# A change to a kernel

A Trainium2 kernel in raw Bass. Each change is traced through the code before it is run; then its result is given, and at the end why.

## The inputs

The reference program's inputs, by name, type and shape:

~~~text
x: float32 [12500, 48]
src: int32 [200000]
dst: int32 [200000]
edge_attr_32: float32 [200000, 32]
edge_attr_48: float32 [200000, 48]
L0_gnn_W1: float32 [128, 128]
L0_gnn_b1: float32 [128]
L0_gnn_W2: float32 [128, 48]
L0_gnn_b2: float32 [48]
L1_gnn_eps: float32 [1]
~~~

## The kernel

This version passes the check below. Parts that the changes do not touch are left out, as marked.

~~~python
from contextlib import ExitStack
import concourse.bass as bass
from concourse import mybir
F32 = mybir.dt.float32
BF16 = mybir.dt.bfloat16
I32 = mybir.dt.int32
U32 = mybir.dt.uint32
ALU = mybir.AluOpType
ACT = mybir.ActivationFunctionType
AX = mybir.AxisListType
N = 12500
D = 48
# ... lines 13 to 15 left out
P = 128
TILES = 4
GE = P * TILES
UNROLL = 4
WIN = 48
GROUPS = -(-E // GE)
ITERS = -(-GROUPS // UNROLL)
LAST = GROUPS - 1 - (ITERS - 1) * UNROLL
SLOTS = ITERS * UNROLL
EPAD = SLOTS * GE
HALVES = SLOTS // 2
CHUNKS = 10
CN = N // CHUNKS
CB = 10
# ... lines 30 to 37 stand in the diff
NORM_EPS = 1e-5
SHARES = (range(0, CHUNKS // 2), range(CHUNKS // 2, CHUNKS))
ROUND = 1.5 * 2 ** 23
assert CHUNKS * NP * CB == N and NP <= P and ACCW >= N and ITERS <= P and CB * D <= GE and WIN + D + DE == P
assert UNROLL * GE + SLOTS * TILES + TROWS // P * D <= ACCW
def build(nc, x, xT, src_tiles, dst_tiles, dst_groups, e32, e48, w1, w2, b1, b2, eps, ident, iota, center, normed, src_rows, src_columns, places,
          earlier, spare, out):
    ctx = ExitStack()
    with ctx:
        def sb(name, shape, dt=F32):
            return ctx.enter_context(nc.sbuf_tensor(name, shape, dt))
        def pb(name, shape, dt=F32):
            return ctx.enter_context(nc.psum_tensor(name, shape, dt))
# ... lines 51 to 54 left out
        x1_dram = nc.dram_tensor("x1_dram", (N, D), F32, kind="Internal").ap()
        table = [nc.dram_tensor(f"table{n}_dram", (TROWS, D), F32, kind="Internal").ap() for n in range(2)]
# ... lines 57 to 63 left out
        res_scale = sb("res_scale", [P, 1])
# ... lines 65 to 67 left out
        ones = sb("ones", [ITERS, P])
        low = sb("low", [ITERS, UNROLL])
        high = sb("high", [ITERS, UNROLL])
        base = sb("base", [ITERS, UNROLL])
        wide = sb("wide", [ITERS, UNROLL])
        normed_sb = sb("normed_sb", [ITERS, 1])
        late = sb("late", [ITERS, UNROLL])
        spread = sb("spread", [ITERS, ITERS, UNROLL])
# ... lines 76 to 83 left out
        w_edge = sb("w_edge", [P, UNROLL, H])
        edgeT = sb("edgeT", [P, 2, GE])
        hT = sb("hT", [H, 2, GE])
        pre1 = sb("pre1", [P, 2, TILES, D])
        msg = sb("msg", [P, 2, TILES, D])
        first_rows = sb("first_rows", [NP, 3, P], I32)
        src_row = sb("src_row", [NP, 2, P], I32)
        row_place = sb("row_place", [NP, P])
        places_sb = sb("places_sb", [NP, CHUNKS])
        at_place = sb("at_place", [NP, 2, CHUNKS, P], BF16)
        src_col = sb("src_col", [P, PAIRS], I32)
# ... lines 95 to 101 stand in the diff
        dst_g = acc[1][0:ITERS, 0:UNROLL * GE].bitcast(I32)
# ... lines 103 to 115 stand in the diff
        earlier_sb = sb("earlier_sb", [P, P])
        spare_sb = sb("spare_sb", [P, 1])
        same = sb("same", [P, P])
        same_earlier = sb("same_earlier", [P, P])
        n_earlier = sb("n_earlier", [P, 1])
        to_spare = sb("to_spare", [P, 1])
        target = sb("target", [P, 1], U32)
        addend = sb("addend", [P, D])
        ps_t = [pb(f"ps_t{k}", [P, GE]) for k in range(2)]
        ps_h = [pb(f"ps_h{k}", [H, GE]) for k in range(2)]
# ... lines 126 to 132 stand in the diff
        s_dst_t = sem("s_dst_t")
        s_ident = sem("s_ident")
        s_normed = sem("s_normed")
        s_const = sem("s_const")
        s_set = sem("s_set")
        s_table = sem("s_table")
        s_spread = sem("s_spread")
        s_wide = sem("s_wide")
        s_windows = sem("s_windows")
        s_n_wide = sem("s_n_wide")
        s_known = sem("s_known")
# ... lines 144 to 147 left out
        s_x = sem("s_x")
# ... lines 149 to 151 left out
        def layer_sems(n):
            per_slot = {"idx": 2, "edges": 2, "window": UNROLL, "rows": UNROLL, "src_row": 2}
            counts = ("onehot", "awin", "stat", "trans", "edgeT", "pre", "h", "msgp", "sum", "msg", "seg", "acc",
                      "parts", "place", "places", "rest", "ten", "picked", "staged", "nodes", "resid", "square", "var", "std", "rstd", "norm")
            return {**{w: sems(f"s{n}_{w}", k) for w, k in per_slot.items()}, **{w: sem(f"s{n}_{w}") for w in counts}}
        def general_sems(n):
            counts = ("zeroed", "table", "idx", "edges", "dst", "rows", "trans", "edgeT", "pre", "h", "msgp", "sum",
                      "msg", "row", "same", "merged", "addend", "added", "step")
            return {w: sem(f"g{n}_{w}") for w in counts}
        S0, S1 = layer_sems(0), layer_sems(1)
        G0, G1 = general_sems(0), general_sems(1)
        block = ctx.enter_context(nc.Block())
        def wait_group(eng, s, i, u, back=0):
            if isinstance(i, int) and UNROLL * i + u - back < 0:
                return
            eng.wait_ge(s, i * UNROLL + (u - back + 1))
        def wait_count(eng, s, h, per, n):
            if isinstance(h, int) and per * h + n <= 0:
                return
            eng.wait_ge(s, h * per + n)
        def peeled(eng, body, count):
            body(0)
            with eng.Fori(1, count) as i:
                body(i)
        def layer(eng, body):
# ... lines 177 to 185 stand in the diff
            return range(LAST + 1 if last_iteration(i) else UNROLL)
        def first_iteration(i):
            return isinstance(i, int) and i == 0
        def last_iteration(i):
            return isinstance(i, int) and i == ITERS - 1
        def first_group(i, u):
            return first_iteration(i) and u == 0
        def last_group(i, u):
            return last_iteration(i) and u == LAST
        def by_width(eng, general, windowed):
            eng.wait_ge(s_known, 2)
            wide_groups = eng.value_load(n_wide_i[0:1, 0:1], min_val=0, max_val=SLOTS)
            with eng.If(wide_groups > 0):
# ... lines 199 to 214 stand in the diff
                sp.dma_start(idx[:, slot:slot + 2, :].rearrange("p g t -> p (g t)"),
                             src_tiles[:, bass.ds(i * (UNROLL * TILES) + h * 2 * TILES, 2 * TILES)]).then_inc(done, 16)
            def next_idx(S, gathered_in, i, h):
                for u in (2 * h, 2 * h + 1):
                    sp.wait_ge(S["rows"][u], gathered_in * (16 * gathered(S, u)) + 16 * gathered(S, u))
                load_idx(S["idx"][h], i, h, 2 * h)
            def load_e32(done, half, slot):
                sp.dma_start(edge[:, slot:slot + 2, :, 2 * D:P].rearrange("p g t f -> p (g t) f"),
                             e32[bass.ds(half, 1), :, :].rearrange("a p (t f) -> (a p) t f", f=DE)).then_inc(done, 16)
            def load_e48(done, half, slot):
                sp.dma_start(e48_sb[:, slot:slot + 2, :, :].rearrange("p g t f -> p (g t f)"),
                             e48[bass.ds(half, 1), :, :].rearrange("a p n -> (a p) n")).then_inc(done, 16)
            load_idx(S0["idx"][0], 0, 0, 0)
            sp.dma_start(dst_g, dst_groups).then_inc(s_dst_g, 16)
            load_idx(S0["idx"][1], 0, 1, 2)
            sp.dma_start(dst_t, dst_tiles).then_inc(s_dst_t, 16)
            def loads0(i, c):
                for u in groups_of(i):
                    if u % 2 == 0:
                        wait_group(sp, S0["trans"], i, u + 1, back=UNROLL)
# ... lines 235 to 237 left out
                    wait_group(sp, S0["awin"], i, u, back=UNROLL)
                    first = sp.value_load(base_row[0:1, bass.ds(i * UNROLL + u, 1)], min_val=0, max_val=N - WIN)
                    sp.dma_start(x_win[:, u, :], xT[:, bass.ds(first, WIN)]).then_inc(S0["window"][u], 16)
                if not last_iteration(i):
                    next_idx(S0, i, i + 1, 0)
                if c is not None:
                    store_chunk(sp, 0, c)
            def loads1(i, c):
                for h in range(2):
                    wait_group(sp, S1["sum"], i, 2 * h + 1, back=UNROLL)
                    load_e48(S1["edges"][h], i * 2 + h, 2 * h)
                    if not last_iteration(i):
                        sp.dma_start(src_row[:, h, :], src_rows[bass.ds(i * 2 + (h + 3), 1), :].to_broadcast([NP, P])).then_inc(S1["src_row"][h], 16)
                    if h == 0 and not first_iteration(i):
                        next_idx(S1, i - 1, i, 1)
                if first_iteration(i):
                    store_chunk(sp, 0, EARLY)
                if not last_iteration(i):
                    next_idx(S1, i, i + 1, 0)
# ... lines 257 to 266 stand in the diff
                loads_and_stores(loads0)
                sp.wait_ge(S0["trans"], GROUPS)
                load_idx(S1["idx"][0], 0, 0, 0)
                load_idx(S1["idx"][1], 0, 1, 2)
                loads1(0, None)
                loads_and_stores(loads1)
                store_chunk(sp, 1, EARLY)
                sp.wait_ge(s_x1, 16 * CHUNKS)
                sp.wait_ge(s_out, 16 * CHUNKS)
            def general_layer(G, n):
                def loads(h):
                    wait_count(sp, G["added"], h, 32 * TILES, 0)
                    sp.dma_start(idx[:, 0:2, :].rearrange("p g t -> p (g t)"),
                                 src_tiles[:, bass.ds(h * 2 * TILES, 2 * TILES)]).then_inc(G["idx"], 16)
                    (load_e48 if n else load_e32)(G["edges"], h, 0)
                sp.wait_ge(G["zeroed"], 1)
                sp.dma_start(table[n].rearrange("(p r) f -> p (r f)", p=P), zero_table).then_inc(G["table"], 16)
# ... lines 284 to 294 stand in the diff
                sp.wait_ge(s_x1, 16 * CHUNKS)
                general_layer(G1, 1)
                for c in range(CHUNKS):
                    store_chunk(sp, 1, c)
                sp.wait_ge(s_out, 16 * CHUNKS)
            by_width(sp, general, windowed)
        @block.gpsimd
        def _(pool):
            def gather(cols, rows_of, index, done):
                pool.indirect_dma_start(out=cols, out_offset=None, in_=rows_of,
                                        in_offset=bass.IndirectOffsetOnAxis(ap=index, axis=0)).then_inc(done, 16)
# ... lines 306 to 313 left out
            def windowed():
                def others(S, rows_of, read):
                    with pool.Fori(1, ITERS - 1) as i:
                        gathers(S, rows_of, read, i)
                    gathers(S, rows_of, read, ITERS - 1)
                others(S0, x, "trans")
                pool.wait_ge(s_x1, 16 * CHUNKS)
                gathers(S1, x1_dram, "sum", 0)
                others(S1, x1_dram, "sum")
            def general_layer(G, n):
                def steps(h):
                    for u in range(2):
# ... lines 326 to 332 left out
                        for t in range(TILES):
                            wait_count(pool, G["addend"], h, 2 * TILES, u * TILES + t + 1)
                            pool.sem_inc(s_passed, 1)
                            pool.indirect_dma_start(out=table[n], in_=addend[:, :], in_offset=None, compute_op=ALU.add,
                                                    out_offset=bass.IndirectOffsetOnAxis(ap=target[:, :], axis=0),
                                                    ).then_inc(G["added"], 16)
                pool.wait_ge(G["table"], 16)
                peeled(pool, steps, HALVES)
            def general():
# ... lines 342 to 344 left out
                pool.wait_ge(s_x1, 16 * CHUNKS)
# ... lines 346 to 348 left out
        def _(act):
            act.dma_start(ident_sb[:, :], ident).then_inc(s_ident, 16)
            act.dma_start(normed_sb[:, :], normed).then_inc(s_normed, 16)
            for dst, src in ((iota_sb[:, :], iota), (w1_dst[:, :], w1[0:D, :]), (w2_sb[:, :], w2), (b1_sb[:, :], b1),
                             (places_sb[:, :], places), (src_col[:, :], src_columns),
                             (first_rows[:, 0, :], src_rows[0:1, :].to_broadcast([NP, P])),
                             (first_rows[:, 1, :], src_rows[1:2, :].to_broadcast([NP, P])),
                             (first_rows[:, 2, :], src_rows[2:3, :].to_broadcast([NP, P])), (b2_sb[:, :], b2.to_broadcast([P, D])), (res_scale[:, :], eps.to_broadcast([P, 1])),
                             (center_sb[:, :], center), (w_full[:, :], w1), (earlier_sb[:, :], earlier), (spare_sb[:, :], spare)):
                act.dma_start(dst, src).then_inc(s_const, 16)
            for u in range(UNROLL):
                act.dma_start(w_edge[D:P, u, :], w1[D:P, :]).then_inc(s_const, 16)
            act.dma_start(acc[0][0:D, 0:N], xT).then_inc(s_xT, 16)
            act.wait_ge(s_const, 16 * N_CONST)
# ... lines 363 to 377 stand in the diff
                    wait_group(act, S0["pre"], i, u, back=2)
                    wait_group(act, S0["trans"], i, u)
                    nc.scalar.activation(edgeT[:, u % 2, :], ps_t[u % 2][:, :], ACT.Copy).then_inc(S0["edgeT"], 1)
                    if c is not None and u == 2:
                        squares_of_sums(0, S0, c)
                    if c is not None and u == 3:
                        deviations(S0, c)
                    wait_group(act, S0["pre"], i, u, back=UNROLL)
                    wait_group(act, S0["awin"], i, u)
                    nc.scalar.activation(w_edge[0:WIN, u, :], ps_a[:, :], ACT.Copy).then_inc(S0["stat"], 1)
                    wait_group(act, S0["msgp"], i, u, back=2)
                    wait_group(act, S0["pre"], i, u)
                    nc.scalar.activation(hT[:, u % 2, :], ps_h[u % 2][:, :], ACT.Relu, bias=b1_sb[:, :]).then_inc(S0["h"], 1)
                    norm_steps_after(0, S0, i, c, u)
            def steps1(i, c):
                for u in groups_of(i):
                    if c is not None and u == 3:
                        squares_of_sums(1, S1, c)
                    wait_group(act, S1["seg"], i, u, back=2)
                    wait_group(act, S1["sum"], i, u)
                    nc.scalar.activation(msg[:, u % 2, :, :], pre1[:, u % 2, :, :], ACT.Relu).then_inc(S1["msg"], 1)
                    norm_steps_after(1, S1, i, c, u)
                    if c is not None and u == 3:
                        deviations(S1, c)
# ... lines 402 to 418 stand in the diff
                    nc.scalar.activation(edgeT[:, 0, :], ps_t[0][:, :], ACT.Copy).then_inc(G0["edgeT"], 1)
                    wait_count(act, G0["pre"], h, 2, u + 1)
                    nc.scalar.activation(hT[:, 0, :], ps_h[0][:, :], ACT.Relu, bias=b1_sb[:, :]).then_inc(G0["h"], 1)
            def general_steps1(h):
                for u in range(2):
                    wait_count(act, G1["sum"], h, 2, u + 1)
                    nc.scalar.activation(msg[:, 0, :, :], pre1[:, 0, :, :], ACT.Relu).then_inc(G1["msg"], 1)
            def general():
                peeled(act, general_steps0, HALVES)
                norm(S0)
                peeled(act, general_steps1, HALVES)
                norm(S1)
# ... lines 431 to 435 left out
        def _(pe):
            pe.wait_ge(s_set, 1)
            pe.wait_ge(s_spread, 1)
            nc.tensor.matmul(ps_t[0][:, 0:SLOTS], lhsT=ones[:, :], rhs=spread[:, :, :].rearrange("p q c -> p (q c)"),
                             start=True, stop=True).then_inc(s_windows, 1)
            pe.wait_ge(s_wide, 1)
            nc.tensor.matmul(ps_t[1][:, 0:UNROLL], lhsT=ones[:, :], rhs=wide[:, :], start=True, stop=True).then_inc(s_n_wide, 1)
            pe.wait_ge(s_ident, 16)
            pe.wait_ge(s_const, 16 * N_CONST)
            def sum_messages(S, i, u, back):
                wait_group(pe, S["acc"], i, u, back=back + 1)
                wait_group(pe, S["msg"], i, u, back=back)
                v = (u - back) % UNROLL
                for t in range(TILES):
                    last = nc.tensor.matmul(ps_s[:, :], lhsT=msg[:, v % 2, t, :], rhs=edge[:, v, t, 0:WIN],
                                            start=(t == 0), stop=(t == TILES - 1))
                last.then_inc(S["seg"], 1)
            def output_layer(i, u, back):
# ... lines 454 to 456 left out
                for t in range(TILES):
                    last = nc.tensor.matmul(ps_m[:, t, :], lhsT=hT[:, v % 2, t * P:(t + 1) * P], rhs=w2_sb[:, :],
                                            start=True, stop=True)
                last.then_inc(S0["msgp"], 1)
            def steps0(i, c):
                for u in groups_of(i):
# ... lines 463 to 468 left out
                    for t in range(TILES):
                        last = nc.tensor.transpose(ps_t[u % 2][:, t * P:(t + 1) * P], edge[:, u, t, :], ident_sb[:, :])
                    last.then_inc(S0["trans"], 1)
                    nc.tensor.matmul(ps_a[:, :], lhsT=x_win[:, u, :], rhs=w1_dst[:, :], start=True, stop=True).then_inc(S0["awin"], 1)
                    if not first_group(i, u):
                        output_layer(i, u, 1)
                    wait_group(pe, S0["stat"], i, u)
                    wait_group(pe, S0["h"], i, u, back=2)
                    wait_group(pe, S0["edgeT"], i, u)
                    nc.tensor.matmul(ps_h[u % 2][:, :], lhsT=w_edge[:, u, :], rhs=edgeT[:, u % 2, :], start=True, stop=True).then_inc(S0["pre"], 1)
# ... lines 479 to 493 stand in the diff
                if 0 in chunks:
                    pe.wait_ge(S1["places"], q + 1)
                for c in chunks:
                    for part in range(PARTS):
                        last = nc.tensor.matmul(ps_picked[odd], lhsT=at_place[:, odd, c, :], rhs=x1_parts[:, c, part, :],
# ... lines 499 to 518 stand in the diff
                last_to_nodes(S1, 1)
            def merge_tiles(G, h, u):
                for t in range(TILES):
                    n = u * TILES + t
                    wait_count(pe, G["dst"], h, 2, u + 1)
                    wait_count(pe, G["same"], h, 2 * TILES, n)
                    nc.tensor.transpose(ps_row, dst_f[:, t:t + 1].to_broadcast([P, P]), ident_sb[:, :]).then_inc(G["row"], 1)
                    wait_count(pe, G["addend"], h, 2 * TILES, n)
                    wait_count(pe, G["msg"], h, 2, u + 1)
                    wait_count(pe, G["same"], h, 2 * TILES, n + 1)
                    nc.tensor.matmul(ps_merged, lhsT=same[:, :], rhs=msg[:, 0, t, :], start=True, stop=True).then_inc(G["merged"], 1)
            def general_steps0(h):
                for u in range(2):
                    pe.wait_ge(G0["edges"], h * 16 + 16)
                    wait_count(pe, G0["rows"], h, 64 * TILES, (u + 1) * 32 * TILES)
                    for t in range(TILES):
                        last = nc.tensor.transpose(ps_t[0][:, t * P:(t + 1) * P], edge[:, u, t, :], ident_sb[:, :])
                    last.then_inc(G0["trans"], 1)
# ... lines 537 to 539 left out
                    for t in range(TILES):
                        last = nc.tensor.matmul(ps_m[:, t, :], lhsT=hT[:, 0, t * P:(t + 1) * P], rhs=w2_sb[:, :], start=True, stop=True)
                    last.then_inc(G0["msgp"], 1)
# ... lines 543 to 552 left out
        def _(dve):
# ... lines 554 to 567 left out
            link(nc.vector.tensor_reduce(low[:, :], by_group, AX.X, ALU.min))
            link(nc.vector.tensor_scalar(base[:, :], low[:, :], float(N - WIN), None, ALU.min))
            dve.wait_ge(s_ident, 16)
            nc.vector.tensor_tensor(spread[:, :, :], ident_sb[0:ITERS, 0:ITERS].unsqueeze(2).to_broadcast([ITERS, ITERS, UNROLL]),
                                    base[:, :].unsqueeze(1).to_broadcast([ITERS, ITERS, UNROLL]), ALU.mult).then_inc(s_spread, 1)
            dve.wait_ge(s_normed, 16)
            nc.vector.tensor_scalar(late[:, :], base[:, :], normed_sb[:, :], None, ALU.is_lt)
            link(nc.vector.tensor_reduce(high[:, :], by_group, AX.X, ALU.max))
            link(nc.vector.tensor_tensor(high[:, :], high[:, :], base[:, :], ALU.subtract))
            nc.vector.scalar_tensor_tensor(wide[:, :], high[:, :], float(WIN), late[:, :], ALU.is_ge, ALU.max).then_inc(s_wide, 1)
            dve.wait_ge(s_windows, 1)
            nc.vector.tensor_copy(base_row[:, :], ps_t[0][0:1, 0:SLOTS]).then_inc(s_known, 1)
            dve.wait_ge(s_n_wide, 1)
            link(nc.vector.tensor_reduce(n_wide[:, :], ps_t[1][0:1, 0:UNROLL], AX.X, ALU.add))
            nc.vector.tensor_copy(n_wide_i[:, :], n_wide[:, :]).then_inc(s_known, 1)
            dve.wait_ge(s_dst_t, 16)
            link(nc.vector.tensor_tensor(rel[:, :, :], dst_t.rearrange("p (g t) -> p g t", t=TILES),
                                         ps_t[0][:, 0:SLOTS].unsqueeze(2).to_broadcast([P, SLOTS, TILES]), ALU.subtract))
            dve.wait_ge(s_const, 16 * N_CONST)
            link(nc.vector.tensor_scalar(res_scale[:, :], res_scale[:, :], 2.0, None, ALU.add))
            def onehot(S, i, u, ahead=0):
                wait_group(dve, S["seg"], i, u, back=UNROLL - ahead)
                for t in range(TILES):
                    last = nc.vector.tensor_scalar(edge[:, (u + ahead) % UNROLL, t, 0:WIN], iota_sb[:, :],
                                                   rel[:, bass.ds(i * UNROLL + u + ahead, 1), t], None, ALU.is_equal)
                last.then_inc(S["onehot"], 1)
            def accumulate(S, n, i, u, back):
                first = dve.value_load(base_row[0:1, bass.ds(i * UNROLL + (u - back), 1)], min_val=0, max_val=N - WIN)
                wait_group(dve, S["acc"], i, u, back=back + 1)
                wait_group(dve, S["seg"], i, u, back=back)
                nc.vector.tensor_tensor(acc[n][0:D, bass.ds(first, WIN)], acc[n][0:D, bass.ds(first, WIN)], ps_s[:, :], ALU.add).then_inc(S["acc"], 1)
            def add_b2(done, slot):
                nc.vector.tensor_tensor(msg[:, slot, :, :], ps_m[:, :, :], b2_sb[:, :].unsqueeze(1).to_broadcast([P, TILES, D]),
                                        ALU.add).then_inc(done, 1)
# ... lines 602 to 605 left out
            def steps0(i, c):
                nc.vector.tensor_copy(acc[1][0:D, bass.ds(i * P, P)], zeros[:, :])
                for u in groups_of(i):
# ... lines 609 to 613 left out
                    norm_steps(S0, c, u, in_psum, feats)
            def tenths(ins, place, done, count):
                nc.vector.tensor_scalar(place, ins, 1.0 / CB, 0.5 / CB - 0.5, ALU.mult, ALU.add).then_inc(done, 1)
                dve.wait_ge(done, count)
                nc.vector.tensor_scalar(place, place, ROUND, None, ALU.add).then_inc(done, 1)
                dve.wait_ge(done, count + 1)
            def find_rests():
                done = S1["rest"]
                tenths(src_col[:, :], col_place[:, :], done, 1)
                nc.vector.tensor_scalar(col_rest[:, :], col_place[:, :], -ROUND, -float(CB), ALU.add, ALU.mult).then_inc(done, 1)
                dve.wait_ge(done, 3)
                nc.vector.tensor_tensor(col_rest[:, :], col_rest[:, :], src_col[:, :], ALU.add).then_inc(done, 1)
                dve.wait_ge(done, 4)
            def find_places(q, odd, row):
                if not isinstance(q, int) or q >= 2:
                    dve.wait_ge(S1["ten"], q - 1)
                tenths(row, row_place[:, :], S1["place"], q * 2 + 1)
                nc.vector.tensor_tensor(at_place[:, odd, :, :], row_place[:, :].unsqueeze(1).to_broadcast([NP, CHUNKS, P]),
                                        places_sb[:, :].unsqueeze(2).to_broadcast([NP, CHUNKS, P]), ALU.is_equal).then_inc(S1["places"], 1)
            def select_rows(q, odd, u):
                dve.wait_ge(S1["ten"], q + 1)
                nc.vector.scalar_tensor_tensor(picked[:, :, :], iota_sb[:, 0:CB].unsqueeze(2).to_broadcast([P, CB, D]),
                                               col_rest[:, bass.ds(q, 1)], ps_picked[odd].rearrange("p (k f) -> p k f", f=D),
                                               ALU.is_equal, ALU.mult).then_inc(S1["picked"], 1)
                dve.wait_ge(S1["picked"], q * 2 + 1)
                nc.vector.tensor_reduce(edge[:, u, TILES - 1, D:2 * D], picked[:, :, :].rearrange("p k f -> p f k"), AX.X,
                                        ALU.add).then_inc(S1["picked"], 1)
            def steps1(i, c):
                for u in groups_of(i):
# ... lines 643 to 649 left out
                    if u % 2:
                        dve.wait_ge(S1["picked"], i * 4 + (2 * (u // 2) + 2))
                    wait_group(dve, S1["msg"], i, u, back=2)
                    dve.wait_ge(S1["edges"][u // 2], i * 16 + 16)
                    dve.wait_ge(S1["rows"][u], i * (16 * gathered(S1, u)) + 16 * gathered(S1, u))
                    nc.vector.tensor_tensor(pre1[:, u % 2, :, :], edge[:, u, :, D:2 * D], e48_sb[:, u, :, :], ALU.add).then_inc(S1["sum"], 1)
                    if not first_group(i, u):
                        accumulate(S1, 1, i, u, 1)
                    norm_steps(S1, c, u, in_resid, resid)
            def as_nodes(t):
                return t.rearrange("p c (k f) -> p (c k) f", f=D)
# ... lines 661 to 698 stand in the diff
                        split(c)
            def windowed():
                onehot(S0, 0, 0)
                dve.wait_ge(s_xT, 16)
                layer(dve, steps0)
# ... lines 704 to 713 stand in the diff
                layer(dve, steps1)
# ... lines 715 to 723 stand in the diff
                    count = [0]
                    def step(ins):
                        count[0] += 1
                        ins.then_inc(G["step"], 1)
                        wait_count(dve, G["step"], h, per_half[0], count[0])
                    for u in range(2):
                        dst_of = dst_t[:, bass.ds(h * (2 * TILES) + u * TILES, TILES)]
                        if n == 0:
                            step(nc.vector.tensor_scalar(dst_idx[:, :], dst_of, 0.0, None, ALU.add))
                        nc.vector.tensor_scalar(dst_f[:, :], dst_of, 0.0, None, ALU.add).then_inc(G["dst"], 1)
                        if n == 0:
                            wait_count(dve, G["msgp"], h, 2, u + 1)
                            add_b2(G["msg"], 0)
                        else:
                            dve.wait_ge(G["edges"], h * 16 + 16)
                            wait_count(dve, G["rows"], h, 32 * TILES, (u + 1) * 16 * TILES)
                            nc.vector.tensor_tensor(pre1[:, 0, :, :], edge[:, u, :, D:2 * D], e48_sb[:, u, :, :], ALU.add).then_inc(G["sum"], 1)
                        for t in range(TILES):
# ... lines 742 to 747 left out
                            step(nc.vector.tensor_reduce(n_earlier[:, :], same_earlier[:, :], AX.X, ALU.add))
                            step(nc.vector.tensor_tensor(to_spare[:, :], spare_sb[:, :], dst_f[:, t:t + 1], ALU.subtract))
                            step(nc.vector.scalar_tensor_tensor(to_spare[:, :], n_earlier[:, :], 0.0, to_spare[:, :], ALU.is_gt, ALU.mult))
                            wait_count(dve, G["added"], h, 32 * TILES, 16 * m)
                            step(nc.vector.tensor_tensor(target[:, :], to_spare[:, :], dst_f[:, t:t + 1], ALU.add))
                            wait_count(dve, G["merged"], h, 2 * TILES, m + 1)
                            nc.vector.tensor_copy(addend[:, :], ps_merged).then_inc(G["addend"], 1)
                    per_half[0] = count[0]
                def center(c):
                    r, f, m = one(resid, c), one(feats, c), one(mean, c)
                    if n == 0:
                        link(nc.vector.tensor_tensor(r, r, f, ALU.add))
                    else:
                        link(nc.vector.scalar_tensor_tensor(r, f, res_scale[0:NP, :], r, ALU.mult, ALU.add))
                    link(nc.vector.tensor_reduce(flat(m), as_nodes(r), AX.X, ALU.add))
                    link(nc.vector.tensor_scalar(m, m, 1.0 / D, None, ALU.mult))
                    nc.vector.tensor_tensor(as_nodes(r), as_nodes(r), over_features(m), ALU.subtract).then_inc(S["resid"], 1)
# ... lines 765 to 776 stand in the diff
                dve.wait_ge(s_xT, 16)
                general_layer(G0, S0, 0, link)
                dve.wait_ge(s_x1, 16 * CHUNKS)
                general_layer(G1, S1, 1, link)
            by_width(dve, general, windowed)
def kernel(**inputs):
    import numpy as np
    import concourse.bacc as bacc
    from concourse.bass_utils import run_bass_kernel_spmd
    x, src, dst = (np.asarray(inputs[k]) for k in ("x", "src", "dst"))
    e32, e48 = np.asarray(inputs["edge_attr_32"]), np.asarray(inputs["edge_attr_48"])
    def padded_rows(a, rows, fill):
        out = np.full((rows,) + a.shape[1:], fill, a.dtype)
        out[:a.shape[0]] = a
        return out
    def by_halves(a):
        f = a.shape[1]
        a = padded_rows(a, EPAD, 0).reshape(HALVES, 2, P, TILES * f)
        return np.ascontiguousarray(a.transpose(0, 2, 1, 3)).reshape(HALVES, P, 2 * TILES * f)
    def by_tiles(a, fill):
        a = padded_rows(a, EPAD, fill).reshape(SLOTS, P, TILES)
        return np.ascontiguousarray(a.transpose(1, 0, 2)).reshape(P, SLOTS * TILES)
    picked_src = np.ascontiguousarray(by_tiles(src, 0).reshape(P, PAIRS, 2, TILES)[:, :, 1, TILES - 1])
    arrays = {
        "x": padded_rows(x, XROWS, 0),
        "xT": np.ascontiguousarray(x.T),
        "src_tiles": by_tiles(src, 0).view(np.uint32),
        "dst_tiles": by_tiles(dst, N),
        "dst_groups": padded_rows(dst, EPAD, dst[-1]).reshape(ITERS, UNROLL * GE),
        "e32": by_halves(e32),
        "e48": by_halves(e48),
        "w1": np.asarray(inputs["L0_gnn_W1"]),
        "w2": np.asarray(inputs["L0_gnn_W2"]),
        "b1": np.asarray(inputs["L0_gnn_b1"]).reshape(H, 1),
        "b2": np.asarray(inputs["L0_gnn_b2"]).reshape(1, D),
        "eps": np.asarray(inputs["L1_gnn_eps"]).reshape(1, 1),
# ... lines 813 to 819 stand in the diff
        "earlier": np.tril(np.ones((P, P), np.float32), -1),
        "spare": (N + 1 + np.arange(P, dtype=np.float32)).reshape(P, 1),
    }
    nc = bacc.Bacc("TRN2", target_bir_lowering=False, num_devices=1)
    args = [nc.dram_tensor(k, a.shape, mybir.dt.from_np(a.dtype), kind="ExternalInput").ap() for k, a in arrays.items()]
    out = nc.dram_tensor("out", (N, D), F32, kind="ExternalOutput").ap()
    build(nc, *args, out)
    return run_bass_kernel_spmd(nc, [arrays], core_ids=[0]).results[0]["out"]
~~~

## The check

Each version is built for the chip and then run in the instruction-level simulator with its race detector on. The run must end, and the outputs must be finite and agree with the reference within bounds. A version can fail by a data race, a semaphore race, a deadlock, NaN or inf, wrong values, a read of memory that it has not written, or a refusal by the build. The simulator fills memory that was never written with NaN and refuses most reads of bytes that still belong to an earlier tile.

## Change 1, to the kernel above

~~~diff
--- before.py
+++ after.py
@@ -30,8 +30,10 @@
 NP = CN // CB
 PAIRS = SLOTS // 2
 PARTS = 3
+HB = CB // 2
+PIECES = 2 * CHUNKS
 EARLY = CHUNKS - 1
-NORM_ITER = ITERS - 1 - EARLY
+NORM_ITER = ITERS - 1 - 2 * EARLY
 ACCW = P * ITERS
 XROWS = N + 1
 TROWS = -(-(XROWS + P) // P) * P
@@ -95,7 +97,7 @@
         col_place = sb("col_place", [P, PAIRS])
         col_rest = sb("col_rest", [P, PAIRS])
         picked = sb("picked", [P, CB, D])
-        split_rest = sb("split_rest", [NP, 1, CB * D])
+        split_rest = sb("split_rest", [NP, 1, HB * D])
         acc = [sb("acc0", [P, ACCW]), sb("acc1", [P, ACCW])]
         x1_parts = (acc[0][0:NP, 0:N].rearrange("p (c n) -> p c n", c=CHUNKS)[:, :, 0:PARTS * CB * D // 2].bitcast(BF16)
                     .rearrange("p c (a n) -> p c a n", a=PARTS))
@@ -103,13 +105,13 @@
         dst_t = acc[1][:, UNROLL * GE:UNROLL * GE + SLOTS * TILES].bitcast(I32)
         zero_table = acc[1][:, UNROLL * GE + SLOTS * TILES:UNROLL * GE + SLOTS * TILES + TROWS // P * D]
         staged = sb("staged", [D, CN])
-        feats = sb("feats", [NP, CHUNKS, CB * D])
-        resid = sb("resid", [NP, CHUNKS, CB * D])
-        square = sb("square", [NP, 2, CB * D])
-        mean = sb("mean", [NP, CHUNKS, CB])
-        var = sb("var", [NP, CHUNKS, CB])
-        std = sb("std", [NP, CHUNKS, CB])
-        rstd = sb("rstd", [NP, CHUNKS, CB])
+        feats = sb("feats", [NP, PIECES, HB * D])
+        resid = sb("resid", [NP, PIECES, HB * D])
+        square = sb("square", [NP, 2, HB * D])
+        mean = sb("mean", [NP, PIECES, HB])
+        var = sb("var", [NP, PIECES, HB])
+        std = sb("std", [NP, PIECES, HB])
+        rstd = sb("rstd", [NP, PIECES, HB])
         dst_idx = sb("dst_idx", [P, TILES], U32)
         dst_f = sb("dst_f", [P, TILES])
         w_full = sb("w_full", [P, H])
@@ -126,7 +128,7 @@
         ps_a = pb("ps_a", [WIN, H])
         ps_m = pb("ps_m", [P, TILES, D])
         ps_s = pb("ps_s", [D, WIN])
-        ps_nodes = pb("ps_nodes", [P, GE])[0:NP, 0:CB * D]
+        ps_nodes = pb("ps_nodes", [P, GE])[0:NP, 0:CB * D].rearrange("p (h n) -> p h n", h=2)
         ps_picked = [ps[:, 0:CB * D] for ps in ps_h]
         ps_row, ps_merged = ps_t[1][:, 0:P], ps_h[1][:, 0:D]
         s_dst_g = sem("s_dst_g")
@@ -177,9 +179,12 @@
             body(0, None)
             with eng.Fori(1, NORM_ITER) as i:
                 body(i, None)
-            with eng.Fori(NORM_ITER, ITERS - 1) as i:
-                body(i, i - NORM_ITER)
+            with eng.Fori(0, EARLY) as c:
+                for h in range(2):
+                    body(c * 2 + (NORM_ITER + h), (c, h))
             body(ITERS - 1, None)
+        def number(piece, after=0):
+            return piece[0] * 2 + (piece[1] + after)
         def gathered(S, u):
             return TILES - 1 if S is S1 and u % 2 else TILES
         def groups_of(i):
@@ -199,16 +204,18 @@
                 general()
             with eng.Else():
                 windowed()
-        def one(t, c):
-            return t[:, bass.ds(c, 1)]
+        def one(t, piece):
+            return t[:, bass.ds(number(piece), 1)]
+        def chunks_of(nodes):
+            return nodes.rearrange("p (c h) n -> p c (h n)", h=2)
         def by_chunk(sums):
             return sums[0:D, 0:N].rearrange("d (c n) -> d c n", c=CHUNKS)
         def by_node(dram):
             return dram.rearrange("(c p k) f -> p c (k f)", c=CHUNKS, p=NP)
         def store_chunk(sp, n, c):
             S, dram, nodes, done = ((S0, x1_dram, feats, s_x1), (S1, out, resid, s_out))[n]
-            sp.wait_ge(S["norm"], c + 1)
-            sp.dma_start(one(by_node(dram), c), one(nodes, c)).then_inc(done, 16)
+            sp.wait_ge(S["norm"], number((c, 1), 1))
+            sp.dma_start(by_node(dram)[:, bass.ds(c, 1)], chunks_of(nodes)[:, bass.ds(c, 1)]).then_inc(done, 16)
         @block.sync
         def _(sp):
             def load_idx(done, i, h, slot):
@@ -257,10 +264,11 @@
                 if c is not None:
                     store_chunk(sp, 1, c)
             def loads_and_stores(loads):
-                with sp.Fori(1, NORM_ITER + 1) as i:
+                with sp.Fori(1, NORM_ITER + 2) as i:
                     loads(i, None)
-                with sp.Fori(NORM_ITER + 1, ITERS - 1) as i:
-                    loads(i, i - (NORM_ITER + 1))
+                with sp.Fori(0, EARLY - 1) as c:
+                    loads(c * 2 + (NORM_ITER + 2), c)
+                    loads(c * 2 + (NORM_ITER + 3), None)
                 loads(ITERS - 1, EARLY - 1)
             def windowed():
                 loads0(0, None)
@@ -284,11 +292,11 @@
                 peeled(sp, loads, HALVES)
                 sp.wait_ge(G["added"], 16 * TILES * SLOTS)
                 sp.wait_ge(G["table"], 16)
-                sp.dma_start(resid[:, :, :], by_node(table[n][0:N, :])).then_inc(G["table"], 16)
+                sp.dma_start(chunks_of(resid), by_node(table[n][0:N, :])).then_inc(G["table"], 16)
             def general():
                 for u in range(UNROLL):
                     sp.wait_ge(S0["rows"][u], 16 * TILES)
-                sp.dma_start(feats[:, :, :], by_node(x[0:N, :])).then_inc(s_x, 16)
+                sp.dma_start(chunks_of(feats), by_node(x[0:N, :])).then_inc(s_x, 16)
                 general_layer(G0, 0)
                 for c in range(CHUNKS):
                     store_chunk(sp, 0, c)
@@ -363,15 +371,15 @@
             def squares(S, slot, centred):
                 nc.scalar.activation(square[:, slot:slot + 1, :], centred, ACT.Square).then_inc(S["square"], 1)
             def deviations(S, c):
-                act.wait_ge(S["var"], c + 1)
+                act.wait_ge(S["var"], number(c, 1))
                 nc.scalar.activation(one(std, c), one(var, c), ACT.Sqrt, bias=norm_eps[0:NP, :], scale=1.0 / D).then_inc(S["std"], 1)
             def squares_of_sums(n, S, c):
-                act.wait_ge(S["resid" if n else "nodes"], c + 1)
-                squares(S, 0, one(resid, c) if n else ps_nodes.unsqueeze(1))
+                act.wait_ge(S["resid" if n else "nodes"], number(c, 1))
+                squares(S, c[1], one(resid, c) if n else ps_nodes[:, c[1]:c[1] + 1, :])
             def norm_steps_after(n, S, i, c, u):
-                if c is not None and u == 0:
+                if c is not None and c[1] == 0 and u == 0:
                     act.wait_ge(S["acc"], i * UNROLL)
-                    nc.scalar.activation(staged[:, :].unsqueeze(1), by_chunk(acc[n])[:, bass.ds(c, 1), :],
+                    nc.scalar.activation(staged[:, :].unsqueeze(1), by_chunk(acc[n])[:, bass.ds(c[0], 1), :],
                                          ACT.Copy).then_inc(S["staged"], 1)
             def steps0(i, c):
                 for u in groups_of(i):
@@ -402,17 +410,19 @@
             def windowed():
                 for n, S, steps in ((0, S0, steps0), (1, S1, steps1)):
                     layer(act, steps)
-                    squares_of_sums(n, S, EARLY)
-                    deviations(S, EARLY)
+                    for h in range(2):
+                        squares_of_sums(n, S, (EARLY, h))
+                    for h in range(2):
+                        deviations(S, (EARLY, h))
             def norm(S):
-                for c in range(CHUNKS + 1):
-                    if c < CHUNKS:
-                        if c >= 2:
-                            act.wait_ge(S["var"], c - 1)
-                        act.wait_ge(S["resid"], c + 1)
-                        squares(S, c % 2, one(resid, c))
-                    if c >= 1:
-                        deviations(S, c - 1)
+                for m in range(PIECES + 1):
+                    if m < PIECES:
+                        if m >= 2:
+                            act.wait_ge(S["var"], m - 1)
+                        act.wait_ge(S["resid"], m + 1)
+                        squares(S, m % 2, one(resid, divmod(m, 2)))
+                    if m >= 1:
+                        deviations(S, divmod(m - 1, 2))
             def general_steps0(h):
                 for u in range(2):
                     wait_count(act, G0["trans"], h, 2, u + 1)
@@ -479,15 +489,15 @@
                     if not first_group(i, u):
                         sum_messages(S0, i, u, 1)
                     if c is not None and u == 1:
-                        pe.wait_ge(S0["staged"], c + 1)
-                        to_nodes(S0, staged[:, :])
+                        pe.wait_ge(S0["staged"], c[0] + 1)
+                        to_nodes(S0, staged[:, :], c[1])
             def steps1(i, c):
                 for u in groups_of(i):
                     wait_group(pe, S1["onehot"], i, u)
                     sum_messages(S1, i, u, 0)
                     if c is not None and u == 1:
-                        pe.wait_ge(S1["staged"], c + 1)
-                        to_nodes(S1, staged[:, :])
+                        pe.wait_ge(S1["staged"], c[0] + 1)
+                        to_nodes(S1, staged[:, :], c[1])
                     if not last_iteration(i):
                         pick_rows(i * 2 + (u // 2 + 2), u // 2, SHARES[u % 2])
             def pick_rows(q, odd, chunks):
@@ -499,20 +509,22 @@
                                                 start=(c == 0 and part == 0), stop=(c == CHUNKS - 1 and part == PARTS - 1))
                 if CHUNKS - 1 in chunks:
                     last.then_inc(S1["ten"], 1)
-            def to_nodes(S, sums):
-                for k in range(CB):
-                    last = nc.tensor.matmul(ps_nodes[:, k * D:(k + 1) * D], lhsT=sums[:, k:k + (NP - 1) * CB + 1:CB],
+            def to_nodes(S, sums, h):
+                for k in range(HB):
+                    first = h * HB + k
+                    last = nc.tensor.matmul(ps_nodes[:, h, k * D:(k + 1) * D], lhsT=sums[:, first:first + (NP - 1) * CB + 1:CB],
                                             rhs=center_sb[:, :], start=True, stop=True)
                 last.then_inc(S["nodes"], 1)
             def last_to_nodes(S, n):
                 pe.wait_ge(S["acc"], GROUPS)
-                to_nodes(S, acc[n][0:D, EARLY * CN:N])
+                for h in range(2):
+                    to_nodes(S, acc[n][0:D, EARLY * CN:N], h)
             def windowed():
                 layer(pe, steps0)
                 output_layer(ITERS - 1, LAST + 1, 1)
                 sum_messages(S0, ITERS - 1, LAST + 1, 1)
                 last_to_nodes(S0, 0)
-                pe.wait_ge(S0["parts"], 4 * CHUNKS)
+                pe.wait_ge(S0["parts"], 4 * PIECES)
                 pick_rows(0, 0, range(CHUNKS))
                 pick_rows(1, 1, range(CHUNKS))
                 layer(pe, steps1)
@@ -661,38 +673,39 @@
             def flat(t):
                 return t.rearrange("p c k -> p (c k)")
             def over_features(t):
-                return flat(t).unsqueeze(2).to_broadcast([NP, CB, D])
+                return flat(t).unsqueeze(2).to_broadcast([NP, HB, D])
             def add_residual(S, c):
-                dve.wait_ge(S["nodes"], c + 1)
-                nc.vector.scalar_tensor_tensor(one(resid, c), one(feats, c), res_scale[0:NP, :], ps_nodes.unsqueeze(1),
+                dve.wait_ge(S["nodes"], number(c, 1))
+                nc.vector.scalar_tensor_tensor(one(resid, c), one(feats, c), res_scale[0:NP, :], ps_nodes[:, c[1]:c[1] + 1, :],
                                                ALU.mult, ALU.add).then_inc(S["resid"], 1)
-            def sum_squares(S, c, slot):
-                dve.wait_ge(S["square"], c + 1)
-                nc.vector.tensor_reduce(flat(one(var, c)), as_nodes(square[:, slot:slot + 1, :]), AX.X, ALU.add).then_inc(S["var"], 1)
+            def sum_squares(S, c):
+                dve.wait_ge(S["square"], number(c, 1))
+                nc.vector.tensor_reduce(flat(one(var, c)), as_nodes(square[:, c[1]:c[1] + 1, :]), AX.X, ALU.add).then_inc(S["var"], 1)
             def divide(S, c, centred, nodes):
-                dve.wait_ge(S["std"], c + 1)
+                dve.wait_ge(S["std"], number(c, 1))
                 nc.vector.reciprocal(one(rstd, c), one(std, c)).then_inc(S["rstd"], 1)
-                dve.wait_ge(S["rstd"], c + 1)
+                dve.wait_ge(S["rstd"], number(c, 1))
                 nc.vector.tensor_tensor(as_nodes(one(nodes, c)), centred, over_features(one(rstd, c)), ALU.mult).then_inc(S["norm"], 1)
             def in_psum(c):
-                return ps_nodes.rearrange("p (k f) -> p k f", f=D)
+                return as_nodes(ps_nodes[:, c[1]:c[1] + 1, :])
             def in_resid(c):
                 return as_nodes(one(resid, c))
             def split(c):
-                x1, parts, rest, done = one(feats, c), one(x1_parts, c), split_rest[:, :, :], S0["parts"]
-                dve.wait_ge(S0["norm"], c + 1)
-                nc.vector.tensor_scalar(parts[:, :, 0, :], x1, 0.0, None, ALU.add).then_inc(done, 1)
-                dve.wait_ge(done, c * 4 + 1)
-                nc.vector.tensor_tensor(rest, x1, parts[:, :, 0, :], ALU.subtract).then_inc(done, 1)
-                dve.wait_ge(done, c * 4 + 2)
-                nc.vector.tensor_scalar(parts[:, :, 1, :], rest, 0.0, None, ALU.add).then_inc(done, 1)
-                dve.wait_ge(done, c * 4 + 3)
-                nc.vector.tensor_tensor(parts[:, :, 2, :], rest, parts[:, :, 1, :], ALU.subtract).then_inc(done, 1)
+                x1, rest, done = one(feats, c), split_rest[:, :, :], S0["parts"]
+                part = [x1_parts[:, bass.ds(c[0], 1), a, c[1] * HB * D:(c[1] + 1) * HB * D] for a in range(PARTS)]
+                dve.wait_ge(S0["norm"], number(c, 1))
+                nc.vector.tensor_scalar(part[0], x1, 0.0, None, ALU.add).then_inc(done, 1)
+                dve.wait_ge(done, number(c) * 4 + 1)
+                nc.vector.tensor_tensor(rest, x1, part[0], ALU.subtract).then_inc(done, 1)
+                dve.wait_ge(done, number(c) * 4 + 2)
+                nc.vector.tensor_scalar(part[1], rest, 0.0, None, ALU.add).then_inc(done, 1)
+                dve.wait_ge(done, number(c) * 4 + 3)
+                nc.vector.tensor_tensor(part[2], rest, part[1], ALU.subtract).then_inc(done, 1)
             def norm_steps(S, c, u, centred, nodes):
                 if c is not None and u == 2 and S is S1:
                     add_residual(S, c)
                 if c is not None and u == (2 if S is S0 else 3):
-                    sum_squares(S, c, 0)
+                    sum_squares(S, c)
                 if c is not None and u == 3:
                     divide(S, c, centred(c), nodes)
                     if nodes is feats:
@@ -704,10 +717,13 @@
                 offset_messages(ITERS - 1, LAST + 1, 1)
                 accumulate(S0, 0, ITERS - 1, LAST + 1, 1)
                 onehot(S1, 0, 0)
-                sum_squares(S0, EARLY, 0)
-                divide(S0, EARLY, in_psum(EARLY), feats)
+                for h in range(2):
+                    sum_squares(S0, (EARLY, h))
+                for h in range(2):
+                    divide(S0, (EARLY, h), in_psum((EARLY, h)), feats)
                 find_places(0, 0, first_rows[:, 0, :])
-                split(EARLY)
+                for h in range(2):
+                    split((EARLY, h))
                 find_places(1, 1, first_rows[:, 1, :])
                 find_rests()
                 find_places(2, 0, first_rows[:, 2, :])
@@ -715,9 +731,12 @@
                 accumulate(S1, 1, ITERS - 1, LAST + 1, 1)
                 dve.wait_ge(S1["ten"], PAIRS)
                 dve.wait_ge(S1["places"], PAIRS + 1)
-                add_residual(S1, EARLY)
-                sum_squares(S1, EARLY, 0)
-                divide(S1, EARLY, in_resid(EARLY), resid)
+                for h in range(2):
+                    add_residual(S1, (EARLY, h))
+                for h in range(2):
+                    sum_squares(S1, (EARLY, h))
+                for h in range(2):
+                    divide(S1, (EARLY, h), in_resid((EARLY, h)), resid)
             def general_layer(G, S, n, link):
                 per_half = [0]
                 def steps(h):
@@ -765,12 +784,13 @@
                 nc.vector.memset(zero_table, 0.0).then_inc(G["zeroed"], 1)
                 peeled(dve, steps, HALVES)
                 dve.wait_ge(G["table"], 32)
-                for c in range(CHUNKS + 1):
-                    if c < CHUNKS:
-                        center(c)
-                        sum_squares(S, c, c % 2)
-                    if c >= 1:
-                        divide(S, c - 1, in_resid(c - 1), resid if n else feats)
+                for m in range(PIECES + 1):
+                    if m < PIECES:
+                        center(divmod(m, 2))
+                        sum_squares(S, divmod(m, 2))
+                    if m >= 1:
+                        last = divmod(m - 1, 2)
+                        divide(S, last, in_resid(last), resid if n else feats)
             def general():
                 link = linked(s_general)
                 dve.wait_ge(s_x, 16)
@@ -813,7 +833,7 @@
         "ident": np.eye(P, dtype=np.float32),
         "iota": np.tile(np.arange(WIN, dtype=np.float32), (P, 1)),
         "center": (np.eye(D) - 1.0 / D).astype(np.float32),
-        "normed": (np.clip(np.arange(ITERS) - NORM_ITER + 1, 0, EARLY) * np.float32(CN)).astype(np.float32).reshape(ITERS, 1),
+        "normed": (np.clip((np.arange(ITERS) - NORM_ITER) // 2 + 1, 0, EARLY) * np.float32(CN)).astype(np.float32).reshape(ITERS, 1),
         "src_rows": padded_rows(np.ascontiguousarray(picked_src.T), PAIRS + 1, 0),
         "src_columns": picked_src,
         "places": (ROUND + NP * np.arange(CHUNKS) + np.arange(NP)[:, None]).astype(np.float32),
~~~

### Trace

1. The hunks in order.
 - Constants: HB=5, PIECES=20, NORM_ITER moves from ITERS-1-9 to ITERS-1-18.
 - split_rest becomes [NP,1,240]. feats and resid become [NP,20,240]; square [NP,2,240]; mean, var, std and rstd [NP,20,5].
 - ps_nodes is viewed as [NP,2,240], still one `pb` of 2 KiB per partition.
 - layer: the loop over c runs two bodies per trip, with piece (c,h). `number` is added.
 - one, chunks_of and store_chunk count pieces; the sync loops are regrouped; the general DMAs use chunks_of.
 - ACT: square slot c[1]; staged is copied only at h==0; the tail does two pieces.
 - PE: to_nodes takes h and runs five matmuls into one half; last_to_nodes does both halves; the parts wait becomes 4*PIECES.
 - DVE: piece counts, part slices, both halves in the tails, general loop over 20 pieces.
 - Host: normed steps once per two iterations.

2. Do the loops cover each iteration once? ACCW=P*ITERS>=N gives ITERS>=98, so NORM_ITER>=79. With ITERS=98, `body(0)`, 1..78, then c=0 gives 79 and 80, c=8 gives 95 and 96, then 97. Sync: 1..80 with None, c=0 gives 81 and 82, c=7 gives 95 and 96, then 97 with chunk 8. Chunk 0 is stored in trip 81 on norm>=2, reached in trip 80. Chunk 8 needs norm>=18, reached in 96. EARLY needs 20, supplied by the DVE tail. The counts meet.

3. Is a chunk final when staged is copied? At i=79 ACT waits acc>=316, so all earlier groups are in. `normed` there is (0)//2+1=1, times 1250; at 80 it is still 1, at 81 it is 2, at 95 it is 9. Any later window below that limit sets `late` and takes the general branch. The limit matches `by_chunk(acc[n])[:, bass.ds(c[0], 1), :]`.

4. staged is now read twice. In trip 80 PE waits staged>=c[0]+1, already true, and reads the other five columns. The overwrite for c=1 in trip 81 follows ACT's `squares_of_sums` in trip 80 (layer 0: nodes>=2; layer 1: resid>=2, which DVE gives after nodes>=2). Ordered.

5. With no staged copy at h==1, what holds PE off ps_nodes while trip 79 still reads it? Layer 0: before to_nodes at u==1, `sum_messages(S0, i, u, 1)` waits acc with back=2, that is acc>=4i=320. The accumulate in steps0 stands among omitted lines; the printed tail call uses back 1, so count 320 would be produced in trip 80 after trip 79's divide on DVE. Layer 1: sum_messages with back=0 waits acc>=4i+1=321, produced by `accumulate(S1, 1, i, u, 1)` at u=1 of trip 80, after trip 79's add_residual. Within a trip, ACT reads first, then square, var, std and DVE's divide form a chain. The steady-state bank handover is closed by these waits.

6. Node layout: half h, column k reads `first = h*HB + k`, step CB. So piece (c,h), partition p, k is node c*1250+p*10+h*5+k. `chunks_of` joins (h n) to 480 columns, the same as `by_node`. The general DMA writes the same view. Agreement holds.

7. split: `part[a]` is [NP,1,240] at c[1]*240; both halves fill the 480 columns that pick_rows reads. Counts: piece m waits 4m+1, 4m+2, 4m+3; total 80=4*PIECES. The next split writes rest only after done>=4m+1, which includes the preceding fourth instruction. Does split((EARLY,0)) overwrite acc[0] while PE still reads EARLY*CN:N for half 1? DVE first executes sum_squares for (EARLY,1), waiting square>=20, which follows nodes>=20. Closed.

8. square slots: piece (c,h) rewrites slot h of (c-1,h), whose sum_squares preceded its var and deviation, which ACT waited for. The general loop waits var>=m-1 before slot m%2 is reused. Those reuses are ordered. Tail deadlock? ACT does squares 0,1 then deviations 0,1; DVE does sums 0,1 then divides 0,1. Layer 1 adds add_residual 0,1 first. Every wait has an earlier producer.

9. The tail on PSUM, layer 0. PE, after acc>=GROUPS, runs `for h in range(2): to_nodes(S, acc[n][0:D, EARLY * CN:N], h)`. Five matmuls fill half 0 and the last increments nodes to 19. With no wait between, five more fill half 1 and raise nodes to 20. ACT's `squares_of_sums(n, S, (EARLY, 0))` waits `number(c, 1)` = 18+1 = 19, then reads `ps_nodes[:, 0:1, :]`. So ACT reads columns 0..239 while PE writes columns 240..479. Are these different banks? 480 fp32 is 1920 bytes, inside one `pb("ps_nodes", [P, GE])` of 512 fp32, exactly one 2 KiB bank; both use partitions 0..124, the same quadrants. The Trainium skill's PSUM page says a TensorE write and a ScalarE or VectorE read in one bank and quadrant collide even at disjoint columns, and must be guarded by semaphore.

10. Does anything else separate them? ACT's next wait for 20 comes after the first read. PE's h=1 matmuls wait on nothing from ACT. Before the change one increment followed all ten matmuls, so the reader met a quiet bank. In steady state the halves come in different trips, as step 5 shows. Only the tail puts them back to back.

11. Layer 1 repeats it: `add_residual(S1, (EARLY, 0))` waits nodes>=19 and DVE reads half 0 while PE fills half 1. Does DVE's earlier wait for ten>=PAIRS help? It orders pick_rows, not the to_nodes that follow the last accumulate.

12. Could half 1's `start=True` damage half 0? The skill says first_mm clears bits, not data, so half 0's values stay; the fault is simultaneous bank access, not a lost sum. In the windowed path ACT's first read is released by half 0's last increment while five matmuls remain on PE, so overlap is expected.

13. Weighing: loop counts, layout, staging, split and the general branch all close on printed lines, apart from the omitted steps0 accumulate. The unordered pair is PE's half 1 against ACT's read of half 0 in the ps_nodes bank at the end of layer 0, met before the layer 1 counterpart. It is a PSUM bank conflict with no semaphore between. The forecast is a data race; doubt remains only over whether disjoint columns of one bank are caught.

Verdict before the run: it fails with a data race (chance of passing: 22 in 100).

### Result

The version failed with a data race.

~~~text
PsumBankConflict: PSUM bank conflict (core 0): Activation READ(ps_nodes) and the earlier PE WRITE(ps_nodes) both use PSUM bank 7, partitions 0-31, and nothing orders them: the earlier instruction is PE instruction #5576 and engine Activation is only synchronized with PE instructions through #5571.
Prior Instruction I-3407 :  PE Matmult out=[dt.float32@ps_nodes_set+432:[[512, 125], [1, 48]]] in=[dt.float32@center_sb_set:[[48, 48], [1, 48]], dt.float32@acc0_set+11259:[[12544, 48], [10, 125]]] start_tensor_calc=True stop_tensor_calc=True tile_size=(64, 128) tile_position=(0, 0)  update:S[s0_nodes]++1
Current Instruction I-2255 : ACT Activation wait:S[s0_nodes]>=19 out=[dt.float32@square_set:[[480, 125], [1, 240]]] in=[dt.float32@ps_nodes_set:[[512, 125], [1, 240]], 0, 1, 0] func=ActivationFunctionType.Square  update:S[s0_square]++1
~~~

## Trying a fix

Steps 9 and 10 found this: `s0_nodes>=19` releases Activation's Square read of half 0 while PE #5576, writing from column 432 in half 1, is still unordered in bank 7. A repair must make the first PSUM reader wait for both tail halves, also before layer 1's `add_residual` (step 11).

~~~diff
--- before.py
+++ after.py
@@ -411,4 +411,5 @@
                 for n, S, steps in ((0, S0, steps0), (1, S1, steps1)):
                     layer(act, steps)
+                    act.wait_ge(S["nodes"], PIECES)
                     for h in range(2):
                         squares_of_sums(n, S, (EARLY, h))
@@ -732,4 +733,5 @@
                 dve.wait_ge(S1["ten"], PAIRS)
                 dve.wait_ge(S1["places"], PAIRS + 1)
+                dve.wait_ge(S1["nodes"], PIECES)
                 for h in range(2):
                     add_residual(S1, (EARLY, h))
~~~

`nodes` reaches PIECES = 20 only after the last matmul of half 1, and PE's two tail calls wait for nothing from the tail reads, so no cycle arises. Layer 0's divide follows both squares through `square` and `std`. No count or buffer changes. In layer 1 the ACT wait is redundant but satisfiable. What remains is a fault in layer 1 or the general branch that the first stop hid; the printed waits there appear closed. Chance of passing: 86 in 100.

The patched version passed the check.

The run confirms that the two waits for `PIECES` close the order in the simulator; the patched version was not run on a chip. It cures the fault and gives up the overlap of half 0's first read with half 1's matmuls. The note's "must make the first PSUM reader wait" is too strong: a PE wait before half 1 in `last_to_nodes`, for `square` at 19 in layer 0 and `resid` at 19 in layer 1, would also order the two accesses (not run). The layer 1 wait was not tested alone, and the ACT wait adds nothing there.

## Why change 1 failed

The Trainium skill's PSUM page gives the rule: two engines may not access one bank and quadrant at once, disjoint columns included. Before the change the tail's single increment followed all ten matmuls, so no reader was released early.

A run on the chip would go wrong where the accesses overlap (not run): that page measures PSUM_COLLISION and wrong read data for a TensorE write against a ScalarE read.

The trace in hindsight. The forecast was right. Steps 9 and 10 decided it, and they hold. Recounted: 79*4 = 316, layer 1's 4*80+1 = 321, 4*20 = 80. The message's acc0 row of 12544 = 128*98 confirms step 2's ITERS of 98. Step 5's layer 0 closing rests on the left-out accumulate in steps0, as it says. Step 13's doubt whether disjoint columns of one bank are caught is settled: they are. Step 11's second fault in layer 1 was not reached by the first run; the patched version holds `add_residual` back there until both halves are written.

To carry over. When one increment over a PSUM bank is split into one per part, check wherever the parts are issued back to back, tails above all, that the first part's reader cannot run while the writer fills the next part of the same bank and quadrant.
